# A change to a kernel

A Trainium2 kernel in Tile for eight cores. Each change is traced through the code before it is run; then its result is given, and at the end why.

## The inputs

From the reference program:

~~~python
kernel_name = 'mk_sandwich_d1_jaxref_r4_8dcafb'
~~~

The reference program's inputs, by name, type and shape, before any split over the cores:

~~~text
L0_attn_x: bfloat16 [2, 2048, 256]
L0_attn_norm_w: bfloat16 [256]
L0_attn_in_proj_w: bfloat16 [1024, 256]
L0_attn_conv_w: bfloat16 [512, 4]
L0_attn_conv_b: bfloat16 [512]
L0_attn_x_proj_w: bfloat16 [48, 512]
L0_attn_dt_proj_w: bfloat16 [512, 16]
L0_attn_dt_proj_b: bfloat16 [512]
L0_attn_A_log: bfloat16 [512, 16]
L0_attn_D: bfloat16 [512]
L0_attn_out_proj_w: bfloat16 [256, 512]
L0_ffn_w1_w: bfloat16 [1024, 256]
L0_ffn_w1_s: bfloat16 [1024]
L0_ffn_w2_w: bfloat16 [1024, 256]
L0_ffn_w2_s: bfloat16 [1024]
L0_ffn_h1_w: bfloat16 [1024, 1024]
L0_ffn_h1_s: bfloat16 [1024]
L0_ffn_h2_w: bfloat16 [1024, 1024]
L0_ffn_h2_s: bfloat16 [1024]
L0_ffn_w3_w: bfloat16 [256, 1024]
L0_ffn_w3_s: bfloat16 [256]
~~~

## The kernel

This version passes the check below. Lines that stand in the diff are not repeated here, as marked.

~~~python
import numpy as np
from concourse import mybir
import concourse.bass as bass
F = mybir.dt.float32
B = mybir.dt.bfloat16
AF = mybir.ActivationFunctionType
OP = mybir.AluOpType
G = [list(range(8))]
ALL = ("core_a", "core_b", "hbm")
NCH = 4
W = 64
CT = 8 * W
def input_shard_spec():
    return {
        "L0_attn_A_log": (("core_b", "hbm"), None),
        "L0_ffn_w1_w": (ALL, None),
        "L0_ffn_w1_s": (ALL,),
        "L0_ffn_w2_w": (ALL, None),
        "L0_ffn_w2_s": (ALL,),
        "L0_ffn_h1_w": (ALL, None),
        "L0_ffn_h1_s": (ALL,),
        "L0_ffn_h2_w": (ALL, None),
        "L0_ffn_h2_s": (ALL,),
        "L0_ffn_w3_w": (None, ALL),
    }
def kernel(tc, ins, outs):
    nc = tc.nc
    ins = {k: v[tuple(slice(None) for _ in v.shape)] for k, v in ins.items()}
    x = ins["L0_attn_x"]
    out = outs[0]
    pid = nc.partition_id()
    bat = pid // 4
    prev = (pid + 7) % 8
    bc_dram = [nc.dram_tensor("bc_dram0", [32, 2, 8, W], B), nc.dram_tensor("bc_dram1", [32, 6, 8, W], B)]
    from contextlib import ExitStack
    with ExitStack() as st:
        cst = st.enter_context(tc.sbuf_pool(name="cst", bufs=1))
        psY = st.enter_context(tc.psum_pool(name="psY", bufs=2))
        psF = st.enter_context(tc.psum_pool(name="psF", bufs=2))
        psS = st.enter_context(tc.psum_pool(name="psS", bufs=1))
        psB = st.enter_context(tc.psum_pool(name="psB", bufs=1))
        sc = st.enter_context(tc.sbuf_pool(name="sc", bufs=3))
        st.enter_context(tc.manual_schedule())
        ff = st.enter_context(tc.sbuf_pool(name="ff", bufs=2))
        pre_cm = tc.sbuf_pool(name="pre", bufs=1)
        pre = pre_cm.__enter__()
        def ps1():
            return psB.tile([128, 512], F, name="sb")
        def ps1p():
            return psS.tile([128, 512], F, name="s1")
        def ps2():
            return psF.tile([128, 2, 512], F, name="f2")
        ident = cst.tile([128, 128], B, name="ident")
        nc.gpsimd.memset(ident[:], 1.0)
        nc.gpsimd.affine_select(out=ident[:], in_=ident[:], compare_op=OP.is_equal, fill=0.0, base=0,
# ... lines 56 to 61 stand in the diff
        xh = pre.tile([6, 256], B, name="xh")
        xh2 = pre.tile([18, 256], B, name="xh2")
        wn = pre.tile([128, 8, 256], B, name="wn")
        cw = pre.tile([128, 4, 4], B, name="cw")
        def load_x(eng, b, c0, c1):
            xb = x[b].rearrange("(c r i) e -> i c r e", c=NCH, r=8)
            eng.dma_start(out=xt[b * W:(b + 1) * W, c0:c1, :].unsqueeze(2), in_=xb[:, c0:c1, bass.ds(pid, 1), :])
        def load_halo(eng, b, c):
            off = prev * W + (W - 3) if c == 0 else pid * W + (c * CT - 3)
# ... lines 71 to 82 stand in the diff
        mdr = nc.inline_tensor(mtab, name="mtab")
        nc.scalar.dma_start(out=msk[:], in_=mdr[bass.ds(pid, 1), :, :].rearrange("a p o -> (a p) o"))
        rows = pre.tile([6, 128], B, name="rows")
        nc.scalar.dma_start(out=rows[4:6, :], in_=ins["L0_attn_norm_w"].rearrange("(o p) -> o p", p=128))
        nc.scalar.dma_start(out=rows[0:4, :], in_=ins["L0_attn_D"].rearrange("(o p) -> o p", p=128))
        cb_row = pre.tile([1, 512], B, name="cb_row")
        nc.scalar.dma_start(out=cb_row[:], in_=ins["L0_attn_conv_b"].unsqueeze(0))
        xpn = pre.tile([48, 512], B, name="xpn")
        nc.sync.dma_start(out=xpn[:], in_=ins["L0_attn_x_proj_w"])
        dwn = pre.tile([128, 4, 16], B, name="dwn")
        nc.sync.dma_start(out=dwn[:], in_=ins["L0_attn_dt_proj_w"].rearrange("(o p) r -> p o r", p=128))
        db_row = pre.tile([1, 512], B, name="db_row")
        nc.sync.dma_start(out=db_row[:], in_=ins["L0_attn_dt_proj_b"].unsqueeze(0))
        al = pre.tile([128, 16], B, name="al")
        nc.sync.dma_start(out=al[:], in_=ins["L0_attn_A_log"])
        for b in range(2):
            load_x(nc.sync, b, 1, 4)
        for c in range(1, NCH):
            for b in range(2):
                load_halo(nc.sync, b, c)
        nc.sync.dma_start(out=wn[:, 4:8, :], in_=ins["L0_attn_in_proj_w"][512:1024, :].rearrange("(o p) i -> p o i", p=128))
        opn = pre.tile([128, 2, 512], B, name="opn")
        nc.sync.dma_start(out=opn[:], in_=ins["L0_attn_out_proj_w"].rearrange("(o p) d -> p o d", p=128))
        fs = pre.tile([6, 128], B, name="fs")
        for k, nm in enumerate(("w1_s", "w2_s", "h1_s", "h2_s")):
            nc.sync.dma_start(out=fs[k:k + 1, :], in_=ins["L0_ffn_" + nm].unsqueeze(0))
        nc.sync.dma_start(out=fs[4:6, :], in_=ins["L0_ffn_w3_s"].rearrange("(o p) -> o p", p=128))
        fw = pre.tile([128, 2, 256], B, name="fw")
        nc.sync.dma_start(out=fw[:, 0, :], in_=ins["L0_ffn_w1_w"])
        nc.sync.dma_start(out=fw[:, 1, :], in_=ins["L0_ffn_w2_w"])
        fh = pre.tile([128, 2, 1024], B, name="fh")
        nc.sync.dma_start(out=fh[:, 0, :], in_=ins["L0_ffn_h1_w"])
        nc.sync.dma_start(out=fh[:, 1, :], in_=ins["L0_ffn_h2_w"])
        f3 = pre.tile([128, 2, 128], B, name="f3")
        nc.sync.dma_start(out=f3[:], in_=ins["L0_ffn_w3_w"].rearrange("(o p) i -> p o i", p=128))
        A = cst.tile([128, 16], F, name="A")
        EPS1 = 1e-5
# ... lines 120 to 147 stand in the diff
        r1 = cst.tile([128, 5], F, name="r1")
        xn = cst.tile([128, NCH, 256], B, name="xn")
        def stats(src, np_, col):
            s6 = ff.tile([128, 6], F, name="s6")
            nc.vector.bn_stats(out=s6[:np_, :], in_=src)
            nc.vector.bn_aggr(out=mv[:np_, col, :], in_=s6[:np_, :])
        rr = pre.tile([128, 5], F, name="rr")
        rt = pre.tile([128, 5], F, name="rt")
        def rms_rstd(c0, c1):
            nc.vector.tensor_scalar(out=rt[:, c0:c1], in0=mv[:, c0:c1, 1], scalar1=1.0 + EPS2, scalar2=EPS1 * EPS2,
                                    op0=OP.mult, op1=OP.add)
            nc.gpsimd.tensor_tensor(out=rr[:, c0:c1], in0=rt[:, c0:c1], in1=mhalf[:, c0:c1], op=OP.pow)
        def normed(src, np_, col):
            h = ff.tile([128, 256], B, name="hb")
            nc.vector.tensor_scalar(out=h[:np_, :], in0=src, scalar1=mv[:np_, col, 0:1], scalar2=rr[:np_, col:col + 1],
                                    op0=OP.subtract, op1=OP.mult)
            return h
        def tok_T(c, h):
            p = ps1()
# ... lines 167 to 172 stand in the diff
        def halo_T(h, np_, c0, c1):
            p = ps1()
            pb = p[:].bitcast(B)
# ... lines 176 to 203 stand in the diff
                for o in range(2):
                    nc.tensor.matmul(p[:, o, :], lhsT=wn[:, q * 2 + o, kk * 128:(kk + 1) * 128],
                                     rhs=dg[:, q * 2 + o, :, :].rearrange("p a b -> p (a b)"), start=True, stop=True)
                if kk == 0:
                    nc.scalar.activation(out=wu[:, kk, q * 2:q * 2 + 2, :], in_=p[:], func=AF.Copy,
                                         scale=cols[:, 4 + kk:5 + kk])
                else:
# ... lines 211 to 218 stand in the diff
        for o in range(4):
            nc.tensor.transpose(pb[:, o * 48:(o + 1) * 48], xpn[:, o * 128:(o + 1) * 128], ident[0:48, 0:48])
        nc.scalar.copy(out=xpT[:].rearrange("p a b -> p (a b)"), in_=pb[:, 0:192])
        dwT = pre.tile([16, 4, 128], B, name="dwT")
        p = ps1()
        pb = p[:].bitcast(B)
        for o in range(4):
            nc.tensor.transpose(pb[0:16, o * 128:(o + 1) * 128], dwn[:, o, :], ident[:])
        nc.scalar.copy(out=dwT[:].rearrange("p a b -> p (a b)"), in_=pb[0:16, 0:512])
        uc = cst.tile([128, 4, NCH, 128], B, name="uc")
        sz = cst.tile([128, 4, NCH, 128], B, name="sz")
        def hview(kk, c0, c1, t):
            return hT[:, kk, c0:c1, :, t:t + W].rearrange("p c b t -> p (c b) t")
        def conv_mm(dst, o, c0, c1):
            n = 0
            for kk in range(2):
                for t in range(4):
                    nc.tensor.matmul(dst, lhsT=wu[:, kk, o, t * 128:(t + 1) * 128], rhs=hview(kk, c0, c1, t),
                                     start=(n == 0), stop=False)
                    n += 1
            w = (c1 - c0) * 128
            nc.tensor.matmul(dst, lhsT=cb_row[:, o * 128:(o + 1) * 128], rhs=ones[:, :w], start=False, stop=True)
        def dt_mm(dst, o, xdt, w):
            nc.tensor.matmul(dst, lhsT=dwT[:, o, :], rhs=xdt[:, :w], start=True, stop=False)
            nc.tensor.matmul(dst, lhsT=db_row[:, o * 128:(o + 1) * 128], rhs=ones[:, :w], start=False, stop=True)
        rA = [cst.tile([128, 8, 2, 1, W], B, name="rA0"), cst.tile([128, 8, 2, 3, W], B, name="rA1")]
        sA = [pre.tile([128, 8, 2, 1, W], B, name="sA0"), pre.tile([128, 8, 2, 3, W], B, name="sA1")]
        xbc = [cst.tile([32, 128], B, name="xbc0"), cst.tile([32, 384], B, name="xbc1")]
# ... lines 247 to 272 stand in the diff
            for o in range(4):
                nc.tensor.matmul(pd[0:16, :w], lhsT=xpT[:, o, 0:16],
                                 rhs=uc[:, o, c0:c1, :].rearrange("p c n -> p (c n)"), start=(o == 0), stop=(o == 3))
# ... lines 276 to 287 stand in the diff
                    nc.scalar.activation(out=ov, in_=v[:, o - o0, :].rearrange("p (c b i) -> p c b i", b=2, i=W),
                                         func=AF.Softplus)
# ... lines 290 to 296 stand in the diff
        opT = cst.tile([128, 4, 256], B, name="opT")
        ucd = cst.tile([128, 4, NCH, 128], B, name="ucd")
        def z_part():
            for kk in range(2):
                p = ps1()
# ... lines 302 to 319 stand in the diff
            for d in range(4):
# ... lines 321 to 337 stand in the diff
        wA = []
        def ffn_weights():
            fsc = cst.tile([128, 6], F, name="fsc")
# ... lines 341 to 347 stand in the diff
                nc.vector.tensor_scalar(out=fd[:, k, :], in0=ident[:], scalar1=fsc[:, k:k + 1], scalar2=None,
                                        op0=OP.mult)
            srcs = [(fw[:, 0, 0:128], 0), (fw[:, 0, 128:256], 0), (fw[:, 1, 0:128], 1), (fw[:, 1, 128:256], 1)]
            srcs += [(fh[:, 0, k * 128:(k + 1) * 128], 2) for k in range(8)]
            srcs += [(fh[:, 1, k * 128:(k + 1) * 128], 3) for k in range(8)]
            srcs += [(f3[:, 0, :], 4), (f3[:, 1, :], 5)]
            for g in range(0, 22, 4):
                p = ps1()
                m = min(4, 22 - g)
# ... lines 357 to 363 stand in the diff
            late = st.enter_context(tc.sbuf_pool(name="late", bufs=1))
            for i, (lo, hi) in enumerate(((0, 4), (4, 12), (12, 20), (20, 22))):
                t = late.tile([128, 8, hi - lo, 128], B, name="wA%d" % i)
# ... lines 367 to 374 stand in the diff
        yps = [None] * NCH
        NG = NCH * 4
        bbt, cbt, dbt, hst = {}, {}, {}, {}
        dat, hct = {}, {}
        def loc(c):
            return (0, 0) if c == 0 else (1, c - 1)
        def load_bc(s):
            if s >= NG:
                return
            c, g = divmod(s, 4)
            part, k = loc(c)
            for d, q, nm in ((bbt, 0, "bb"), (cbt, 1, "cb")):
                t = sc.tile([128, 4, CT], B, name=nm)
                src = bc_dram[part][q * 16 + g * 4:q * 16 + g * 4 + 4, bass.ds(bat + 2 * k, 1), :, :]
                nc.sync.dma_start(out=t[:], in_=src.rearrange("n s r i -> n (s r i)").unsqueeze(0)
                                  .to_broadcast([128, 4, CT]))
                d[s] = t
        def rview(c, q):
            part, k = loc(c)
            return rA[part][:, :, q, k, :]
        def emit_exp(q):
# ... lines 396 to 402 stand in the diff
            return s % 5 == 2
        def emit_db(s, k):
            if s >= NG:
                return
            c, g = divmod(s, 4)
            if k == 0:
                dbt[s] = sc.tile([128, 4, 8, W], B, name="db", bufs=2)
            bv = bbt[s][:].rearrange("p n (r i) -> p n r i", r=8)
            if on_pool(s):
                nc.gpsimd.tensor_tensor(out=dbt[s][:, k, :, :], in0=bv[:, k, :, :], in1=rview(c, 1), op=OP.mult)
            elif k == 1:
                nc.vector.tensor_tensor(out=dbt[s][:], in0=bv,
                                        in1=rview(c, 1).unsqueeze(1).to_broadcast([128, 4, 8, W]), op=OP.mult)
        def emit_scan(q):
            s, k = divmod(q, 4)
            c, g = divmod(s, 4)
            n = g * 4 + k
            if k == 0:
                hst[s] = sc.tile([128, 4, CT], B, name="hs", bufs=2)
            nc.vector.tensor_tensor_scan(
                out=hst[s][:, k, :], data0=dat.pop(q)[:].rearrange("p r i -> p (r i)"),
                data1=dbt[s][:, k, :, :].rearrange("p r i -> p (r i)"),
                initial=state[:, n:n + 1], op0=OP.mult, op1=OP.add)
        def emit_hc(q):
            s, k = divmod(q, 4)
            c, g = divmod(s, 4)
            t = sc.tile([128, CT], B, name="hc", bufs=6)
            nc.gpsimd.tensor_tensor(out=t[:], in0=hst[s][:, k, :], in1=cbt[s][:, k, :], op=OP.mult)
            hct[q] = t
            if k == 3 and c < NCH - 1:
                nc.gpsimd.tensor_copy(out=state[:, g * 4:g * 4 + 4], in_=hst[s][:, :, CT - 1])
        def emit_ysum(q):
            if q < 0:
                return
            c, n = divmod(q, 16)
            if n == 0:
# ... lines 439 to 445 stand in the diff
            nc.vector.bn_stats(out=s6[:], in_=src)
            nc.vector.bn_aggr(out=m[:], in_=s6[:])
            e = ff.tile([128, 1], F, name="e1")
# ... lines 449 to 467 stand in the diff
                                    in1=sz[:, :, c, :].rearrange("p o (b i) -> p b o i", b=2), op=OP.mult)
            po = ps1p()
            nc.tensor.matmul(po[:, :256], lhsT=ident[:], rhs=xn[:, c, :], start=True, stop=False)
            for o in range(4):
                nc.tensor.matmul(po[:, :256], lhsT=ucd[:, o, c, :], rhs=opT[:, o, :], start=False, stop=False)
# ... lines 473 to 484 stand in the diff
            nc.vector.tensor_scalar(out=hb[:], in0=x1[:], scalar1=m[:, 0:1], scalar2=r[:], op0=OP.subtract, op1=OP.mult)
            pt_ = ps1p()
# ... lines 487 to 540 stand in the diff
                    out=out[b, c * CT:(c + 1) * CT, :].rearrange("(r i) e -> i r e", r=8),
                    in_=og[b * W:(b + 1) * W, :, :])
# ... lines 543 to 596 stand in the diff
~~~

## The check

Each version is built for the chip and then run in the instruction-level simulator with its race detector on. The run must end, and the outputs must be finite and agree with the reference within bounds. A version can fail by a data race, a semaphore race, a deadlock, NaN or inf, wrong values, a read of memory that it has not written, or a refusal by the build. The simulator fills memory that was never written with NaN and refuses most reads of bytes that still belong to an earlier tile. Tile gives a tile its slot at its first write; tiles of one tag take their slots in the order in which the code first writes them, while other ready work may be reordered; a deadlock over slots is found when the kernel is built.

## Change 1, to the kernel above

~~~diff
--- before.py
+++ after.py
@@ -56,6 +56,8 @@
                                 pattern=[[-1, 128]], channel_multiplier=1)
         mhalf = cst.tile([128, 8], F, name="mhalf")
         nc.gpsimd.memset(mhalf[:], -0.5)
+        wsrc = pre.tile([128, 512], B, name="wsrc")
+        nc.vector.memset(wsrc[:], 0.0)
         ones = cst.tile([1, 512], B, name="ones")
         nc.vector.memset(ones[:], 1.0)
         xt = cst.tile([128, NCH, 256], B, name="xt")
@@ -71,12 +73,17 @@
             s = c * 2 + b if c == 0 else c * 2 + b - 2
             t = xh if c == 0 else xh2
             eng.dma_start(out=t[3 * s:3 * s + 3, :], in_=x[b, bass.ds(off, 3), :])
+        nc.gpsimd.dma_start(out=cw[:], in_=ins["L0_attn_conv_w"].rearrange("(o p) k -> p o k", p=128))
         load_x(nc.sync, 0, 0, 1)
         load_x(nc.scalar, 1, 0, 1)
-        nc.scalar.dma_start(out=cw[:], in_=ins["L0_attn_conv_w"].rearrange("(o p) k -> p o k", p=128))
-        load_halo(nc.sync, 0, 0)
+        nc.sync.dma_start(out=wn[:, 0:4, :], in_=ins["L0_attn_in_proj_w"][0:512, :].rearrange("(o p) i -> p o i", p=128))
+        load_halo(nc.scalar, 0, 0)
         load_halo(nc.scalar, 1, 0)
-        nc.sync.dma_start(out=wn[:, 0:4, :], in_=ins["L0_attn_in_proj_w"][0:512, :].rearrange("(o p) i -> p o i", p=128))
+        act0 = pre.tile([1, 8], B, name="act0")
+        nc.scalar.activation(out=act0[:], in_=ones[:, 0:8], func=AF.Silu)
+        for k in range(12):
+            p = ps2()
+            nc.tensor.matmul(p[:, 0, :], lhsT=ident[:], rhs=wsrc[:], start=True, stop=True)
         msk = pre.tile([6, 1], F, name="msk")
         mtab = np.ones((8, 6, 1), np.float32)
         mtab[0, 0:6] = 0.0
@@ -120,28 +127,33 @@
         EPS2 = 1.1920928955078125e-07
         bg = []
         busy = [False]
-        def tick():
-            for it in list(bg):
-                try:
-                    next(it)
-                except StopIteration:
-                    bg.remove(it)
+        now = [0.0]
+        def spawn(it, front=False):
+            bg.insert(0 if front else len(bg), [it, now[0]])
+        def tick(dt):
+            now[0] += dt
+            for e in list(bg):
+                while e[1] <= now[0]:
+                    try:
+                        e[1] = max(e[1], now[0] - 0.7) + next(e[0])
+                    except StopIteration:
+                        bg.remove(e)
+                        break
         def drain(it):
             for _ in it:
                 pass
-        def exchange(dst, src, stream, **kw):
+        def exchange(dst, src, stream, lat=3.5, **kw):
             while busy[0]:
-                yield
+                yield 0.5
             busy[0] = True
             cm = tc.collective(replica_groups=G, shared_outs=[dst], sems=1, stream=stream)
             cc = cm.__enter__()
             n = cc.remote_dma_broadcast_einops(dst, src, remote_sem=cc.sems[0], **kw)
-            for _ in range(EXW[0]):
-                yield
+            yield lat
             cc.wait_inc(cc.sems[0], n, acquire=[dst])
             cm.__exit__(None, None, None)
             busy[0] = False
-        EXW = [0]
+        ready = {}
         mv = pre.tile([128, 5, 2], F, name="mv")
         nc.gpsimd.memset(mv[:], 1.0)
         hT = pre.tile([128, 2, NCH, 2, W + 3], B, name="hT")
@@ -167,6 +179,7 @@
             pb = p[:].bitcast(B)
             for kk in range(2):
                 nc.tensor.transpose(pb[:, kk * 128:(kk + 1) * 128], h[:, kk * 128:(kk + 1) * 128], ident[:])
+            yield 1.5
             nc.vector.tensor_copy(
                 out=hT[:, :, c, :, 3:],
                 in_=pb[:, 0:256].rearrange("p (k b i) -> p k b i", k=2, b=2))
@@ -176,28 +189,31 @@
             for kk in range(2):
                 nc.tensor.transpose(pb[:, kk * np_:(kk + 1) * np_], h[:np_, kk * 128:(kk + 1) * 128],
                                     ident[0:np_, 0:np_])
+            yield 1.5
             nc.vector.tensor_copy(out=hT[:, :, c0:c1, :, 0:3].rearrange("p k c b t -> p k (c b) t"),
                                   in_=pb[:, 0:2 * np_].rearrange("p (k s t) -> p k s t", k=2, t=3))
         cols = cst.tile([128, 6], F, name="cols")
         dg = pre.tile([128, 4, 4, 128], B, name="dg")
-        def mk_dg(o):
-            nc.vector.tensor_tensor(
+        def mk_dg(o, eng):
+            eng.tensor_tensor(
                 out=dg[:, o, :, :], in0=ident[:].unsqueeze(1).to_broadcast([128, 4, 128]),
                 in1=cw[:, o, :].unsqueeze(2).to_broadcast([128, 4, 128]), op=OP.mult)
         wu = pre.tile([128, 2, 4, 512], B, name="wu")
         wz = pre.tile([128, 2, 512], B, name="wz")
-        for o in range(4):
-            mk_dg(o)
+        mk_dg(2, nc.gpsimd)
+        stats(xt[:, 0, :], 128, 1)
+        stats(xh[:, :], 6, 0)
+        mk_dg(0, nc.vector)
+        rms_rstd(0, 2)
+        mk_dg(1, nc.vector)
+        mk_dg(3, nc.gpsimd)
+        nc.vector.tensor_tensor(out=rr[0:6, 0:1], in0=rr[0:6, 0:1], in1=msk[:, :], op=OP.mult)
+        h0 = normed(xt[:, 0, :], 128, 1)
+        hh0 = normed(xh[:, :], 6, 0)
         p = ps1()
         pb = p[:].bitcast(B)
         nc.tensor.transpose(pb[:, 0:6], rows[:, :], ident[0:6, 0:6])
         nc.vector.tensor_copy(out=cols[:], in_=pb[:, 0:6])
-        stats(xt[:, 0, :], 128, 1)
-        stats(xh[:, :], 6, 0)
-        rms_rstd(0, 2)
-        nc.vector.tensor_tensor(out=rr[0:6, 0:1], in0=rr[0:6, 0:1], in1=msk[:, :], op=OP.mult)
-        h0 = normed(xt[:, 0, :], 128, 1)
-        hh0 = normed(xh[:, :], 6, 0)
         for q in range(2):
             for kk in range(2):
                 p = ps2()
@@ -211,8 +227,8 @@
                     nc.vector.tensor_scalar(out=wu[:, kk, q * 2:q * 2 + 2, :], in0=p[:], scalar1=cols[:, 4 + kk:5 + kk],
                                             scalar2=None, op0=OP.mult)
             if q == 0:
-                tok_T(0, h0)
-                halo_T(hh0, 6, 0, 1)
+                drain(tok_T(0, h0))
+                drain(halo_T(hh0, 6, 0, 1))
         xpT = pre.tile([128, 4, 48], B, name="xpT")
         p = ps1()
         pb = p[:].bitcast(B)
@@ -247,26 +263,25 @@
         def pre_main(part):
             c0, c1 = (0, 1) if part == 0 else (1, 4)
             w = (c1 - c0) * 128
-            def run(mm, fin):
+            def run(mm, fin, cost):
                 if part == 0:
                     p = ps1()
                     v = p[:].rearrange("p (o n) -> p o n", o=4)
                     for o in range(4):
                         mm(v[:, o, :], o)
-                    yield
                     fin(v, 0, 4)
                 else:
+                    ps = [ps2(), ps2()]
+                    for o in range(4):
+                        mm(ps[o // 2][:, o % 2, :w], o)
+                        yield cost
+                    yield 0.7
                     for q in range(2):
-                        p = ps2()
-                        for o in range(2):
-                            mm(p[:, o, :w], q * 2 + o)
-                            yield
-                        yield
-                        fin(p[:, :, :w], q * 2, q * 2 + 2)
+                        fin(ps[q][:, :, :w], q * 2, q * 2 + 2)
             yield from run(lambda d, o: conv_mm(d, o, c0, c1),
                            lambda v, o0, o1: nc.scalar.activation(
-                               out=uc[:, o0:o1, c0:c1, :].rearrange("p o c n -> p o (c n)"), in_=v, func=AF.Silu))
-            yield
+                               out=uc[:, o0:o1, c0:c1, :].rearrange("p o c n -> p o (c n)"), in_=v, func=AF.Silu), 2.0)
+            yield 3.0
             xdt = pre.tile([16, w], B, name="xdt%d" % part)
             p = ps2()
             pd, pc = p[:, 0, :], p[:, 1, :]
@@ -276,12 +291,14 @@
             for o in range(4):
                 nc.tensor.matmul(pc[0:32, :w], lhsT=xpT[:, o, 16:48],
                                  rhs=uc[:, o, c0:c1, :].rearrange("p c n -> p (c n)"), start=(o == 0), stop=(o == 3))
-            yield
+            yield 2.5
             nc.vector.tensor_copy(out=xdt[:], in_=pd[0:16, :w])
             nc.vector.tensor_copy(out=xbc[part][:], in_=pc[0:32, :w])
             sv = sA[part][:].rearrange("p (b o) q c i -> p q o c b i", b=2)
+            yield 0.7
             yield from exchange(bc_dram[part][:], xbc[part][:].rearrange("p (s i) -> p s i", i=W), "bc",
                                 repeat="R n s i -> S n s R i")
+            ready["bc%d" % part] = True
             def fin_dt(v, o0, o1):
                 for o in range(o0, o1):
                     ov = sv[:, 0, o, :, :, :]
@@ -290,7 +307,8 @@
                     (nc.vector if part == 0 else nc.gpsimd).tensor_tensor(
                         out=sv[:, 1, o, :, :, :], in0=ov,
                         in1=uc[:, o, c0:c1, :].rearrange("p c (b i) -> p c b i", b=2), op=OP.mult)
-            yield from run(lambda d, o: dt_mm(d, o, xdt, w), fin_dt)
+            yield from run(lambda d, o: dt_mm(d, o, xdt, w), fin_dt, 0.7)
+            yield 4.0 if part else 0
             yield from exchange(rA[part][:].rearrange("p r q c i -> p r (q c i)"),
                                 sA[part][:].rearrange("p r q c i -> p r (q c i)"), "a2a",
                                 rearrange="R p S f -> S p R f")
@@ -302,18 +320,20 @@
                 for o in range(4):
                     nc.tensor.matmul(p[:, o * 128:(o + 1) * 128], lhsT=wn[:, 4 + o, kk * 128:(kk + 1) * 128],
                                      rhs=ident[:], start=True, stop=True)
-                yield
+                yield 1.2
                 nc.scalar.activation(out=wz[:, kk, :], in_=p[:], func=AF.Copy, scale=cols[:, 4 + kk:5 + kk])
+            ps = [ps2(), ps2()]
             for q in range(2):
-                yield
-                p = ps2()
+                yield 1.4
                 for o in range(2):
                     for kk in range(2):
-                        nc.tensor.matmul(p[:, o, :], lhsT=wz[:, kk, (q * 2 + o) * 128:(q * 2 + o + 1) * 128],
+                        nc.tensor.matmul(ps[q][:, o, :], lhsT=wz[:, kk, (q * 2 + o) * 128:(q * 2 + o + 1) * 128],
                                          rhs=hview(kk, 0, 4, 3), start=(kk == 0), stop=(kk == 1))
-                yield
-                nc.scalar.activation(out=sz[:, q * 2:q * 2 + 2, :, :].rearrange("p o c n -> p o (c n)"), in_=p[:],
+            yield 2.0
+            for q in range(2):
+                nc.scalar.activation(out=sz[:, q * 2:q * 2 + 2, :, :].rearrange("p o c n -> p o (c n)"), in_=ps[q][:],
                                      func=AF.Silu)
+            yield 3.5
         def misc():
             p = ps1()
             pb = p[:].bitcast(B)
@@ -321,17 +341,17 @@
                 for o in range(2):
                     nc.tensor.transpose(pb[:, d * 256 + o * 128: d * 256 + (o + 1) * 128],
                                         opn[:, o, d * 128:(d + 1) * 128], ident[:])
-            yield
+            yield 1.4
             nc.scalar.copy(out=opT[:].rearrange("p a b -> p (a b)"), in_=pb[:, :])
             t = pre.tile([128, 4], F, name="t4")
             nc.vector.tensor_scalar(out=t[:], in0=mv[:, 1:5, 1], scalar1=EPS1, scalar2=None, op0=OP.add)
             nc.gpsimd.tensor_tensor(out=r1[:, 0:4], in0=t[:], in1=mhalf[:, 0:4], op=OP.pow)
             for o in range(4):
-                yield
+                yield 1.4
                 nc.vector.scalar_tensor_tensor(out=ucd[:, o, :, :], in0=uc[:, o, :, :], scalar=cols[:, o:o + 1],
                                                in1=sz[:, o, :, :], op0=OP.mult, op1=OP.mult)
             for c in range(NCH):
-                yield
+                yield 1.4
                 nc.vector.tensor_scalar(out=xn[:, c, :], in0=xt[:, c, :], scalar1=mv[:, c + 1, 0:1],
                                         scalar2=r1[:, c:c + 1], op0=OP.subtract, op1=OP.mult)
         fT = cst.tile([128, 22, 128], B, name="fT")
@@ -341,7 +361,7 @@
             p = ps1()
             pb = p[:].bitcast(B)
             nc.tensor.transpose(pb[:, 0:6], fs[:, :], ident[0:6, 0:6])
-            yield
+            yield 1.4
             nc.vector.tensor_copy(out=fsc[:], in_=pb[:, 0:6])
             fd = pre.tile([128, 6, 128], B, name="fd")
             for k in range(6):
@@ -357,7 +377,7 @@
                 for k in range(m):
                     s, d = srcs[g + k]
                     nc.tensor.matmul(p[:, k * 128:(k + 1) * 128], lhsT=s, rhs=fd[:, d, :], start=True, stop=True)
-                yield
+                yield 1.4
                 nc.scalar.copy(out=fT[:, g:g + m, :].rearrange("p a b -> p (a b)"), in_=p[:, 0:m * 128])
         def ffn_gather():
             pre_cm.__exit__(None, None, None)
@@ -367,8 +387,9 @@
                 wA.append(t)
             for i, (lo, hi) in enumerate(((0, 4), (4, 12), (12, 20), (20, 22))):
                 yield from exchange(wA[i][:].rearrange("p r a b -> p r (a b)"),
-                                    fT[:, lo:hi, :].rearrange("p a b -> p (a b)"), "w", repeat="R p f -> S p R f")
-                yield
+                                    fT[:, lo:hi, :].rearrange("p a b -> p (a b)"), "w", repeat="R p f -> S p R f",
+                                    lat=8.0 if hi - lo == 8 else 3.5)
+                ready["w%d" % i] = True
         state = cst.tile([128, 16], F, name="state")
         nc.gpsimd.memset(state[:], 0.0)
         yr = [None] * NCH
@@ -396,7 +417,7 @@
             if q >= NG * 4:
                 return
             c, n = divmod(q, 16)
-            t = sc.tile([128, 8, W], F, name="da", bufs=8)
+            t = sc.tile([128, 8, W], F, name="da", bufs=14)
             nc.scalar.activation(out=t[:], in_=rview(c, 0), func=AF.Exp, scale=A[:, n:n + 1])
             dat[q] = t
         def on_pool(s):
@@ -439,7 +460,7 @@
                 yps[c] = psY.tile([128, CT], F, name="yps")
             nc.tensor.matmul(yps[c][:], lhsT=ident[:], rhs=hct.pop(q)[:], start=(n == 0), stop=(n == 15))
             if n == 15:
-                bg.insert(0, post(c))
+                spawn(post(c), front=True)
         def rstd(src):
             s6 = ff.tile([128, 6], F, name="s6")
             m = ff.tile([128, 2], F, name="m2")
@@ -449,19 +470,19 @@
             nc.vector.tensor_scalar(out=e[:], in0=m[:, 1:2], scalar1=EPS1, scalar2=None, op0=OP.add)
             r = ff.tile([128, 1], F, name="rs")
             nc.gpsimd.tensor_tensor(out=r[:], in0=e[:], in1=mhalf[:, 0:1], op=OP.pow)
-            yield
-            yield
+            yield 2.1
             return m, r
         def post(c):
+            yield 1.4
             ys = ff.tile([128, 8, W], B, name="ys")
             nc.scalar.copy(out=ys[:].rearrange("p r i -> p (r i)"), in_=yps[c][:])
-            yield
+            yield 1.0
             yrt = ff.tile([128, 8, W], B, name="yr")
             yield from exchange(yrt[:], ys[:], "y", rearrange="R p S f -> S p R f")
-            yield
-            while ready.get("post"):
-                yield
-            ready["post"] = True
+            yield 0.3
+            while ready.get("half1") or "misc" not in ready:
+                yield 0.7
+            ready["half1"] = True
             g = ff.tile([128, 4, 2, W], B, name="g")
             nc.vector.tensor_tensor(out=g[:].rearrange("p o b i -> p b o i"),
                                     in0=yrt[:].rearrange("p (b o) i -> p b o i", b=2),
@@ -473,12 +494,12 @@
             for o in range(4):
                 nc.tensor.matmul(po[:, :256], lhsT=g[:, o, :, :].rearrange("p b i -> p (b i)"), rhs=opT[:, o, :],
                                  start=False, stop=(o == 3))
-            yield
+            yield 2.5
             m1, ra = yield from rstd(po[:, :256])
-            x1 = ff.tile([128, 256], F, name="x1")
+            x1 = ff.tile([128, 256], F, name="x1", bufs=4)
             nc.vector.scalar_tensor_tensor(out=x1[:], in0=po[:, :256], scalar=ra[:], in1=xt[:, c, :],
                                            op0=OP.mult, op1=OP.add)
-            k1 = ff.tile([128, 1], F, name="k1")
+            k1 = ff.tile([128, 1], F, name="k1", bufs=4)
             nc.vector.tensor_tensor(out=k1[:], in0=m1[:, 0:1], in1=ra[:], op=OP.mult)
             m, r = yield from rstd(x1[:])
             hb = ff.tile([128, 256], B, name="hb")
@@ -487,54 +508,59 @@
             pb_ = pt_[:].bitcast(B)
             for kk in range(2):
                 nc.tensor.transpose(pb_[:, kk * 128:(kk + 1) * 128], hb[:, kk * 128:(kk + 1) * 128], ident[:])
-            yield
-            hbT = ff.tile([128, 2, 128], B, name="hbT")
+            yield 1.5
+            hbT = ff.tile([128, 2, 128], B, name="hbT", bufs=4)
             nc.vector.tensor_copy(out=hbT[:].rearrange("p a b -> p (a b)"), in_=pb_[:, 0:256])
-            while "w" not in ready:
-                yield
+            ready["half1"] = False
+            while ready.get("half2") or "w0" not in ready:
+                yield 0.7
+            ready["half2"] = True
             w12, wh1, wh2, w3 = wA
             p1 = psF.tile([128, 8, 128], F, name="f2")
             p2 = psF.tile([128, 8, 128], F, name="f2")
-            for o in range(8):
-                for kk in range(2):
-                    nc.tensor.matmul(p1[:, o, :], lhsT=w12[:, o, kk, :], rhs=hbT[:, kk, :], start=(kk == 0), stop=(kk == 1))
-            yield
-            for o in range(8):
-                for kk in range(2):
-                    nc.tensor.matmul(p2[:, o, :], lhsT=w12[:, o, 2 + kk, :], rhs=hbT[:, kk, :], start=(kk == 0), stop=(kk == 1))
+            for h, pp in ((0, p1), (2, p2)):
+                for o in range(8):
+                    for kk in range(2):
+                        nc.tensor.matmul(pp[:, o, :], lhsT=w12[:, o, h + kk, :], rhs=hbT[:, kk, :], start=(kk == 0),
+                                         stop=(kk == 1))
+                yield 1.4
             a1 = ff.tile([128, 8, 128], B, name="a1")
             nc.scalar.activation(out=a1[:], in_=p1[:], func=AF.Silu)
-            yield
-            yield
+            yield 3.0
             nc.vector.tensor_tensor(out=a1[:], in0=a1[:], in1=p2[:], op=OP.mult)
             prev_a = a1
-            for wgt in (wh1, wh2):
+            yield 1.4
+            for wi, wgt in ((1, wh1), (2, wh2)):
+                while "w%d" % wi not in ready:
+                    yield 0.7
                 ph = psF.tile([128, 8, 128], F, name="f2")
                 for o in range(8):
                     for kk in range(8):
                         nc.tensor.matmul(ph[:, o, :], lhsT=wgt[:, o, kk, :], rhs=prev_a[:, kk, :],
                                          start=(kk == 0), stop=(kk == 7))
-                    if o in (2, 5):
-                        yield
-                yield
+                    yield 0.7
+                yield 0.7
                 a2 = ff.tile([128, 8, 128], B, name="a2")
                 nc.scalar.activation(out=a2[:], in_=ph[:], func=AF.Gelu)
                 prev_a = a2
-                yield
-            pq = ps1p()
+                yield 2.5
+            while "w3" not in ready:
+                yield 0.7
+            pq = ps1()
             for kk in range(8):
                 nc.tensor.matmul(pq[:, :256], lhsT=prev_a[:, kk, :], rhs=w3[:, kk, :, :].rearrange("p a b -> p (a b)"),
                                  start=(kk == 0), stop=(kk == 7))
-            yield
+            ready["half2"] = False
+            yield 2.0
             m, r = yield from rstd(pq[:, :256])
             k2 = ff.tile([128, 1], F, name="k2")
             nc.vector.scalar_tensor_tensor(out=k2[:], in0=m[:, 0:1], scalar=r[:], in1=k1[:], op0=OP.mult, op1=OP.add)
             f = ff.tile([128, 256], F, name="fo")
             nc.vector.scalar_tensor_tensor(out=f[:], in0=pq[:, :256], scalar=r[:], in1=x1[:], op0=OP.mult, op1=OP.add)
-            ready["post"] = False
             ob = ff.tile([128, 256], B, name="ob")
             nc.vector.tensor_scalar(out=ob[:], in0=f[:], scalar1=k2[:], scalar2=None, op0=OP.subtract)
             og = ff.tile([128, 8, 256], B, name="og")
+            yield 0.7
             yield from exchange(og[:], ob[:], "o", repeat="R p f -> S p R f")
             for b in range(2):
                 nc.sync.dma_start(
@@ -543,54 +569,57 @@
         def rest_norms():
             for c in range(1, NCH):
                 stats(xt[:, c, :], 128, c + 1)
-                yield
+                yield 0.7
             stats(xh2[:, :], 18, 0)
             rms_rstd(0, 5)
-            yield
-            yield
+            yield 2.0
             for c in range(1, NCH):
-                tok_T(c, normed(xt[:, c, :], 128, c + 1))
-                yield
-            halo_T(normed(xh2[:, :], 18, 0), 18, 1, 4)
+                yield from tok_T(c, normed(xt[:, c, :], 128, c + 1))
+            yield from halo_T(normed(xh2[:, :], 18, 0), 18, 1, 4)
         def background():
             yield from rest_norms()
             yield from pre_main(1)
             ready["pre"] = True
             yield from z_part()
             yield from misc()
+            ready["misc"] = True
             yield from ffn_weights()
             yield from ffn_gather()
-            ready["w"] = True
-        ready = {}
         drain(pre_main(0))
         nc.scalar.activation(out=A[:], in_=al[:], func=AF.Exp)
         nc.vector.tensor_scalar(out=A[:], in0=A[:], scalar1=-1.0, scalar2=None, op0=OP.mult)
-        EXW[0] = 2
-        bg.append(background())
+        spawn(background())
         LAG = 3
-        load_bc(0)
-        load_bc(1)
-        for q in range(4):
-            emit_exp(q)
-            emit_db(0, q)
+        AHEAD = 10
+        nl = ne = 0
+        def need(key):
+            while key not in ready:
+                tick(0.7)
         for q in range(NG * 4):
             s, k = divmod(q, 4)
-            if k == 0:
-                load_bc(s + 2)
-            emit_exp(q + 4)
+            while nl <= min(s + 2, NG - 1) and (nl < 4 or "bc1" in ready or nl <= s + 1):
+                if nl >= 4:
+                    need("bc1")
+                load_bc(nl)
+                nl += 1
+            if q == 0:
+                for i in range(4):
+                    emit_exp(i)
+                    emit_db(0, i)
+                ne = 4
+            if q >= 12:
+                need("pre")
+            for i in range(2):
+                if ne < min(q + AHEAD, NG * 4) and (ne < 16 or "pre" in ready):
+                    emit_exp(ne)
+                    ne += 1
+            tick(0.7)
             emit_scan(q)
             emit_hc(q)
             emit_db(s + 1, k)
             emit_ysum(q - LAG)
-            tick()
-            tick()
-            if q < 10:
-                tick()
-            elif q == 10:
-                while "pre" not in ready:
-                    tick()
+            tick(0.7)
         for q in range(NG * 4 - LAG, NG * 4):
             emit_ysum(q)
-        EXW[0] = 0
         while bg:
-            tick()
+            tick(0.7)
~~~

### Trace

1. The hunks in order.
 - Lines 56 to 73: `wsrc` (pre, 1 KiB) and its memset; the `cw` load moves to the gpsimd queue; a halo load changes queue; `act0`; 12 warm-up matmuls into tag `f2`.
 - Line 120: `tick(dt)` with timed yields; `exchange` takes `lat`; `ready` is created early.
 - Lines 167 to 211: `tok_T` and `halo_T` become generators; `mk_dg` is split over Vector and GpSimd; `cols` moves later.
 - Lines 247 to 302: `run` holds two `f2` tiles; `z_part` does too; key `bc1`.
 - Lines 321 to 367: delays; keys `w0` to `w3`.
 - Line 396: `da` bufs 14.
 - Lines 439 to 543: `post` has two locks, `half1` and `half2`; `x1`, `k1`, `hbT` get bufs 4; `pq` moves to `sb`.
 - The rest: `rest_norms`, `background`, the main loop with `AHEAD = 10` and `need`.

2. Warm-up. The matmul reads `ident` (GpSimd writes) and `wsrc` (Vector memset), both written earlier in the code. `p[:, 0, :]` is 512 fp32, one bank, within the limit in the Trainium skill's PSUM page. The tiles have no reader; 12 tiles over 2 slots are successive TensorE writes, so no slot waits on a later instruction. `act0` reads `ones[:, 0:8]` after its memset. Closed.

3. Setup. `cw` is loaded before any `mk_dg`; o = 2, 0, 1, 3 are all made, before q = 0 reads 0, 1 and q = 1 reads 2, 3. GpSimd order is mk_dg(2), pow, mk_dg(3); Vector is stats, mk_dg(0), `rt`, mk_dg(1), the mask multiply. Pow waits on `rt`, the mask on pow: no cycle. GpSimd touches SBUF only here. `cols` is still written before the `wu` scaling. Every caller of the new generators uses `drain` or `yield from`, so no body is skipped.

4. Are all yields numeric? The hunks replace or remove the bare ones in `rstd`, `post`, `z_part`, `misc`, `ffn_weights`, `ffn_gather`, `rest_norms`, `pre_main`, `run` and `exchange`. `yield 4.0 if part else 0` gives a number. `need` can end because `tick` advances `now` and the background sets the keys.

5. PSUM slots. psY 2 banks, psF 4, psS 1, psB 1: eight. In pre_main(1) conv takes both `f2` slots, `fin` reads both, then the x_proj tile, then the dt pair; all readers are emitted before the next pair. z_part's pair is first written after pre_main ends. `post` uses `f2` only after `w0`, later than z_part. p1, p2 take two slots; the first `ph` follows the Silu of p1, the second follows the multiply of p2.

6. Does `pq = ps1()` collide with background use of `sb`? `pq` follows `while "w3" not in ready`, and `w3` is set at the end of ffn_gather, after the last `ps1` in ffn_weights. `half2` is freed before `pq` is read, though. The reads come at 2.0 and 4.1; the next post must pass p1, p2 and two loops of eight 0.7 yields, above 20, before its own `pq`. The old tile's readers are emitted first. `s1` is used only under `half1`.

7. Main loop, first trips. q = 0 loads nl = 0, 1, 2; s = 1 loads 3. At s = 2, nl = 4 is loaded only if `bc1` is ready. At q = 12, `nl <= s + 1` is 4 <= 4, so `need("bc1")` and then the load. `emit_db(4, 0)` at q = 12 therefore finds `bbt[4]`, and `need("pre")` stands before it, so `rA[1]` has arrived. With 3 slots, loading s+2 replaces s-1, whose last `hc` was emitted already.

8. `emit_exp`: ne runs 4, 6, 8, 10, 12, then 14, 15, 16 and stops there without `pre`. At q = 12 it becomes 18 or stays further ahead. The scan of q always has its `da`. At most 10 are unconsumed (q to q+9) against 14 slots. At the end `min(q + AHEAD, 64)` bounds it. Closed.

9. Space. sc: bb 12288, cb 12288, da 28672, db 8192, hs 8192, hc 6144, sum 75776 bytes. cst is near 35 KiB, ff near 30 KiB, pre near 46 KiB (late is 45056 and replaces it). The total is about 185 KiB against about 208 usable per the Trainium skill's SBUF page; not close.

10. Can posts pile up on the two `yr` slots? Post 0 spawns at q = 18, post 1 at 34, post 2 at 50, post 3 in the tail. `pre` is ready by q = 12; z_part takes 10.7 and misc 12.6 units, with 1.4 units per q, so `misc` comes near q = 29. Post 0 reads its `yrt` about there. ffn_weights takes about 9.8, so gather begins near q = 36.

11. ffn_gather now has no yield between exchanges, so it keeps `busy` for 3.5 + 8 + 8 + 3.5 = 23, to about q = 53. Post 1 may be starved until then. Post 1 and post 2 then hold one `ys` each, and post 0's was consumed: two slots suffice. Post 2 stands in front in `bg` and may exchange first; it takes one `yr` slot, post 1 the other. Post 3 reuses the slot of the earlier of them, whose `g` multiply is emitted near q = 56 to 57, while post 3 exchanges past q = 66. No slot waits on a later reader.

12. Two posts in `rstd` at once (one in half1, one in its tail): tags `m2` and `rs` have 2 slots. A half1 post's first pair is last read at `k1`, before its second `rstd`. Suppose the tail post allocates first and the half1 post next; the half1 post allocates again only after its own 2.1. The tail post's wake, 2.1 after an earlier start, is due no later, and its reads of `m`, `r` follow at once. With both in one tick, the front post allocates first and reuses its own slot. A third holder would need two tails within 2.1, but `half2` separates them by over 20.

13. Long-lived `x1`, `k1`, `hbT`: one per post, 4 posts, 4 slots. `a1`, `a2` stay under `half2` until `pq` has been emitted. `ob` and `og` have 2 slots, and tails are far apart.

14. pre is exited in ffn_gather. After it, `post` reads `xn`, `sz`, `ucd`, `opT`, `xt`, `mhalf`, `ident`, all cst. `w12, wh1, wh2, w3 = wA` runs after `w0`, when all four tiles are in the list; each is read after its own key, set after `wait_inc`.

15. Collectives: `busy` admits one at a time, and the Python order is the same on every core. The wait precedes `ready` and any reader in every exchange. The innards of `tc.collective` are not printed, but the calls keep their form.

16. Weighing: no fault was found. The riskiest new access is `pq` in `sb` read after `half2` is released, closed by the "w3" wait and the 0.7 yields in the `ph` loops. Second is the starved `y` exchange, closed by the spawn times. The forecast is a pass, with the remaining doubt on slot order in the tail.

Verdict before the run: it passes the check (chance of passing: 80 in 100).

### Result

The version passed the check.

## Why change 1 passed

A near version deadlocked:

~~~text
concourse.bass_interp.DeadlockException: Deadlock detected!
Tile x1_1599 (needed by I-1600, InstTensorScalarPtr from kernel.py::500) is waiting for a slot of tag 'x1' (without tag= or offset=, a tile's tag is its name) of pool 'ff' (bufs=2); all of that tag's slots are held by x1_1360, x1_1485.
If the tiles on a line above must be live at the same time, raise bufs= for their tag or give some of them another tag.
Core 0, ins I-1602, InstTensorTensor from kernel.py::503 deadlocked waiting for instruction I-1600, InstTensorScalarPtr from kernel.py::500 to start in instruction I-1602
[cut]
~~~

From that version to this one:

~~~diff
--- before.py
+++ after.py
@@ -481,5 +481,5 @@
             yield from exchange(yrt[:], ys[:], "y", rearrange="R p S f -> S p R f")
             yield 0.3
-            while ready.get("half1"):
+            while ready.get("half1") or "misc" not in ready:
                 yield 0.7
             ready["half1"] = True
@@ -497,8 +497,8 @@
             yield 2.5
             m1, ra = yield from rstd(po[:, :256])
-            x1 = ff.tile([128, 256], F, name="x1")
+            x1 = ff.tile([128, 256], F, name="x1", bufs=4)
             nc.vector.scalar_tensor_tensor(out=x1[:], in0=po[:, :256], scalar=ra[:], in1=xt[:, c, :],
                                            op0=OP.mult, op1=OP.add)
-            k1 = ff.tile([128, 1], F, name="k1")
+            k1 = ff.tile([128, 1], F, name="k1", bufs=4)
             nc.vector.tensor_tensor(out=k1[:], in0=m1[:, 0:1], in1=ra[:], op=OP.mult)
             m, r = yield from rstd(x1[:])
@@ -510,5 +510,5 @@
                 nc.tensor.transpose(pb_[:, kk * 128:(kk + 1) * 128], hb[:, kk * 128:(kk + 1) * 128], ident[:])
             yield 1.5
-            hbT = ff.tile([128, 2, 128], B, name="hbT")
+            hbT = ff.tile([128, 2, 128], B, name="hbT", bufs=4)
             nc.vector.tensor_copy(out=hbT[:].rearrange("p a b -> p (a b)"), in_=pb_[:, 0:256])
             ready["half1"] = False
@@ -583,4 +583,5 @@
             yield from z_part()
             yield from misc()
+            ready["misc"] = True
             yield from ffn_weights()
             yield from ffn_gather()
~~~

The change frees `half1` as soon as `hbT` is copied, so a post can wait for "w0" or `half2` while later posts run their first half. Each waiting post still owes reads of its `x1` and `k1` in its tail: `in1=x1[:]` for `f`, `in1=k1[:]` for `k2`. `hbT` is owed to the p1 and p2 matmuls.

This is where it could break, and the near version did. With two `x1` slots, `x1_1360` and `x1_1485` were still held when a third post reached its `x1` write, I-1600. The code writes that third `x1` before the tail that would free a slot. Under `manual_schedule` the written order likely stands, so I-1600 waits for a read placed behind it. The message reports I-1602, likely the `k1` multiply, waiting on I-1600.

The passing version gives `x1`, `k1` and `hbT` `bufs=4`. `NCH = 4` creates four posts, each writing one tile of each tag, so no write needs an earlier tile's release. That both slots were still held comes from the message; that a tile keeps its slot until its last access is how the framework releases tiles, and the message does not spell it out. The diff also makes `half1` wait for "misc", which keeps a post from reading `xn`, `ucd` and `opT` ahead of the code that writes them; the message does not report that, and the gate gives `x1` no slot. Raising `x1` alone was not run; `k1` and `hbT` live across the same waits and would likely have been next.

The trace in hindsight. The forecast was right. Step 13 decided it: "one per post, 4 posts, 4 slots" covers the tag the near run ran out of. It gave the count without the mechanism, a third write placed ahead of the first tail read, and step 16 ranked `pq` riskiest although the nearest failure lay in `x1`. Step 15 rested on the unprinted collective helper; steps 10 to 12 on times counted in yields. The simulator's pass settles that the build finds no slot cycle, the doubt step 16 kept about the tail; it says nothing about a chip.

To carry over. When a lock over a generator's stages is released earlier, list every tile that is read after the release and count how many generators can hold one at once. Give each such tag that many slots, because with fewer, under `manual_schedule`, a later write emitted before the earlier tail's read on the same engine can close a cycle.
